# A change to a kernel

A Trainium2 kernel in raw Bass. Each change is traced through the code before it is run; then its result is given, and at the end why.

## The inputs

From the reference program:

~~~python
kernel_name = 'mk_conv_seq_d4_conv_nchw256_r4_36d872'
~~~

The reference program's inputs, by name, type and shape:

~~~text
x: float32 [4, 64, 16, 16]
L0_conv_Wq: float32 [32, 64]
L0_conv_bq: float32 [32]
L0_conv_Wk: float32 [32, 64]
L0_conv_bk: float32 [32]
L0_conv_Wv: float32 [64, 64]
L0_conv_bv: float32 [64]
L1_conv_Wf: float32 [8, 64]
L1_conv_bf: float32 [8]
L1_conv_Wg: float32 [8, 64]
L1_conv_bg: float32 [8]
L1_conv_Wh: float32 [64, 64]
L1_conv_bh: float32 [64]
L1_conv_gamma: float32 [1]
L2_conv_Wq: float32 [64, 64]
L2_conv_Wk: float32 [64, 64]
L2_conv_Wv: float32 [64, 64]
L2_conv_gamma: float32 [1]
L3_conv_gn_w: float32 [64]
L3_conv_gn_b: float32 [64]
L3_conv_qkv_w: float32 [192, 64]
L3_conv_qkv_b: float32 [192]
L3_conv_proj_w: float32 [64, 64]
L3_conv_proj_b: float32 [64]
L3_conv_gproj_w: float32 [64, 64]
L3_conv_gproj_b: float32 [64]
~~~

## The kernel

This version passes the check below. Parts that the changes do not touch are left out, as marked.

~~~python
from contextlib import ExitStack
import numpy as np
import concourse.bass as bass
from concourse import mybir
B, C, N = 4, 64, 256
PAIRS = 2
P = 128
HALF = N // 2
HID0 = 32
HID1 = 8
HEADS, HD = 8, 8
GROUP = 2
# ... lines 13 to 15 left out
QUAD = 32
MAXROW = KINDS3 * HD
HPG = P // QUAD
EPS = 1e-5
VALUES0 = 4
GROUPS = [
    [("w0", P), ("cols", 16)],
    [("ident", P), ("w1", P), ("wv1", P), ("vb1", P)],
    [("nq2", P), ("nk2", P), ("wv2", P), ("gavg", P)],
    [("wq3", P), ("wk3", P), ("wv3", P), ("wg3", P), ("wp3", P)],
    [("wv0", P)],
]
COLS = ["b0", "b1", "bv0", "gamma1", "gamma2", "bq3", "bk3", "ones_rows",
        "gn_w", "gn_b", "proj_b", "gproj_b", "minus_ones_rows", "bv3"]
# ... lines 30 to 38 left out
def conv_attention_chain(nc: bass.Bass, x: bass.AP, pack: bass.AP, out: bass.AP):
# ... lines 40 to 44 left out
    R = range(PAIRS)
    UNITS = 4 * PAIRS
    with ExitStack() as ctx:
        def sb(name, shape, dt=f32):
            return ctx.enter_context(nc.sbuf_tensor(name, shape, dt))
        def pair_sb(name, shape, dt=f32):
            return [sb(f"{name}{p}", shape, dt) for p in R]
        def pair_sem(name):
            return [ctx.enter_context(nc.semaphore(f"{name}{p}")) for p in R]
        W = sb("W", [P, width])
        def w(name):
            a, n = where[name]
            return W[:, a:a + n]
        def col(name):
            a = where["cols"][0] + COLS.index(name)
            return W[:, a:a + 1]
        ident = w("ident")
        ident_r = sb("ident_r", [P, P], f32r)
        idle = sb("idle", [P, N], f32r)
        one_rows = sb("one_rows", [P, P])
        feature_bias = sb("feature_bias", [P, 2])
        X = pair_sb("X", [P, N])
        Qs = pair_sb("Q", [P, N])
        K0s = pair_sb("K0", [2 * HID0, N])
        A2 = sb("A2", [P, P])
        V = pair_sb("V", [P, 2, P])
        VS = pair_sb("VS", [P, 2, P])
        NM = [[sb(f"NM{p}{b}", [P, 2]) for b in range(2)] for p in R]
        SUM = pair_sb("SUM", [P, 2, 2])
        RS = pair_sb("RS", [P, 2, 2])
        RB = pair_sb("RB", [P, N])
        ATT = pair_sb("ATT", [P, N])
        E = [[sb(f"E{p}{b}", [P, 2, N]) for b in range(2)] for p in R]
# ... lines 78 to 84 stand in the diff
        KH, KL = pair_sb("KH", [P, N], f32r), pair_sb("KL", [P, N], f32r)
        sel = {k: sb(f"sel_{k}", [P, 2, HEADS, QUAD], f32r) for k in ("qh", "ql", "kh", "kl")}
        QKS = [sb(f"QKS{i}", [P, 2, N], f32r) for i in range(4)]
# ... lines 88 to 94 stand in the diff
        ON = pair_sb("ON", [P, 2, 2, C])
        OT = pair_sb("OT", [P, N])
        Y = pair_sb("Y", [P, N])
        PS = [ctx.enter_context(nc.psum_tensor(f"PS{p}", [P, 2048], f32)) for p in R]
        bank_a = [PS[p][:, 0:512] for p in R]
        bank_b = [PS[p][:, 512:1024] for p in R]
        bank_c = [PS[p][:, 1024:1536] for p in R]
        bank_d = [PS[p][:, 1536:2048] for p in R]
        s_low, s_high = PS[0][:, 0:1024], PS[1][:, 1024:2048]
# ... lines 104 to 112 stand in the diff
        prep_vector = ctx.enter_context(nc.semaphore("prep_vector"))
        ones_set = ctx.enter_context(nc.semaphore("ones_set"))
        idle_set = ctx.enter_context(nc.semaphore("idle_set"))
        prep_pool = ctx.enter_context(nc.semaphore("prep_pool"))
        q_made, k_made, v_made = pair_sem("q_made"), pair_sem("k_made"), pair_sem("v_made")
        q_out, k_out, v_out = pair_sem("q_out"), pair_sem("k_out"), pair_sem("v_out")
        a2_made = ctx.enter_context(nc.semaphore("a2_made"))
        a2_out = ctx.enter_context(nc.semaphore("a2_out"))
# ... lines 121 to 130 left out
        x_new = pair_sem("x_new")
        stat = pair_sem("stat")
        group_mean, rstd, xn_out, gfeat_made = (pair_sem(n) for n in
                                                ("group_mean", "rstd", "xn_out", "gfeat_made"))
        q_high, q_low, k_high, k_low = (pair_sem(n) for n in ("q_high", "q_low", "k_high", "k_low"))
        stacked, stack_out, scores3, maxima3, max_high, max_parts = (
            ctx.enter_context(nc.semaphore(n)) for n in
            ("stacked", "stack_out", "scores3", "maxima3", "max_high", "max_parts"))
        aug_made, aug_out, scores_t, exps3, mixed3 = (
            ctx.enter_context(nc.semaphore(n)) for n in
            ("aug_made", "aug_out", "scores_t", "exps3", "mixed3"))
# ... lines 142 to 147 stand in the diff
        y_out, stored = pair_sem("y_out"), pair_sem("stored")
        def rows_of_maxima(u):
            return AUGW[u % 2][:, :, :].rearrange("q h (j r) -> q h j r", r=QUAD)
        def t_of(u, two):
            return t_late if two == 1 and u >= 6 else t_banks
        def mix_of(u):
            if u == 6:
# ... lines 155 to 165 stand in the diff
            for p in R:
                sp.dma_start(X[p][:, :], x_pairs[p]).then_inc(x_loaded[p], 16)
            for g, (a, z) in enumerate(spans):
                if g not in (0, VALUES0):
                    sp.dma_start(W[:, a:z], pack[:, a:z]).then_inc(w_loaded[g], 16)
            for p in R:
# ... lines 172 to 178 left out
        def _(pool):
            pool.memset(one_rows[:, :], 1.0).then_inc(ones_set, 1)
            for p in R:
                pool.memset(AUGW[p][:, :, :].bitcast(f32), 0.0).then_inc(prep_pool, 1)
                pool.memset(VA[p][:, :, :, :, :], 0.0).then_inc(prep_pool, 1)
# ... lines 184 to 187 left out
            for p in R:
                pool.memset(VA[p].rearrange("t h b e r -> t (h b e) r")[:, :, HD:HD + 1], 1.0)\
                    .then_inc(prep_pool, 1)
            pool.wait_ge(w_loaded[1], 16)
            pool.tensor_copy(ident_r[:, :], ident).then_inc(prep_pool, 1)
            fold = ident.rearrange("p (b h d) -> p b h d", b=2, d=HD)
            for side, low in (("q", Q_LOW), ("k", K_LOW)):
                for kind in range(KINDS3):
                    part = side + ("l" if kind in low else "h")
# ... lines 197 to 203 stand in the diff
                rows, maxima_u = rows_of_maxima(u), NM3[u % 2][:, :, :]
                pool.wait_ge(maxima3, 2 * u + 2)
                if u >= 2:
                    pool.wait_ge(aug_made, u - 1)
                pool.tensor_copy(rows[:, :, :, MAXROW], maxima_u).then_inc(max_high, 1)
                pool.wait_ge(max_high, u + 1)
# ... lines 210 to 218 stand in the diff
        def _(pe):
            def keep_clock(n, bank):
                for _ in range(n):
                    pe.matmul(bank[:, 0:N], idle[:, 0:P], idle[:, :], start=True, stop=True)
            def halves(t, rows, half):
                return t[rows, half * HALF:(half + 1) * HALF]
# ... lines 225 to 233 stand in the diff
                                   start=True, stop=True)
                mm.then_inc(v_made[p], 1)
            def values1(p):
                if p == 0:
                    pe.wait_ge(ones_set, 1)
                for half in range(2):
                    to = bank_c[p][:, N + half * P:N + (half + 1) * P]
                    pe.matmul(to, one_rows[:, :], w("vb1"), start=True, stop=False)
                    mm = pe.matmul(to, X[p][:, half * HALF:(half + 1) * HALF], w("wv1"),
                                   start=False, stop=True)
                mm.then_inc(v_made[p], 1)
            def spread_reciprocals(layer, p):
# ... lines 246 to 248 left out
                elif layer == 2:
                    pe.wait_ge(rows_out[1 - p], 1 + p)
                for half in range(2):
                    at = p * N + half * HALF
                    for b in range(2):
                        mm = pe.matmul(bank_d[1][b * C:(b + 1) * C, at:at + HALF],
                                       RS[p][:, b, half:half + 1].broadcast_to([P, C]),
                                       ident, start=True, stop=True)
                mm.then_inc(rows_made[p], 1)
            def project(layer, p):
# ... lines 259 to 262 left out
                else:
                    if p == 0:
                        pe.wait_ge(w_loaded[layer], 16)
                    pe.wait_ge(x_new[p], layer)
# ... lines 267 to 269 left out
                pe.matmul(bank_a[p][:, 0:N], lhs, X[p][:, :], start=True, stop=True)\
                    .then_inc(q_made[p], 1)
            def query_key_product():
                pe.wait_ge(w_loaded[2], 16)
                pe.matmul(bank_d[0][:, 0:P], w("nq2"), w("nk2"), start=True, stop=True)\
                    .then_inc(a2_made, 1)
            def out_bias_product():
                pe.wait_ge(w_loaded[3], 16)
                pe.matmul(bank_d[0][:, P:P + 1], w("wp3"), col("bv3"), start=True,
                          stop=True).then_inc(out_bias_made, 1)
            def score(layer, p):
# ... lines 281 to 284 left out
                rhs = X[p] if layer == 2 else K0s[p]
                size = C if layer == 2 else QUAD
                for half in range(2):
                    for b in range(2):
                        rows = slice(b * size, (b + 1) * size)
                        bank = (bank_a, bank_b)[b][p]
                        mm = pe.matmul(bank[:, half * N:(half + 1) * N], halves(lhs, rows, half),
                                       rhs[rows, :], start=True, stop=True)
                        if half == 1:
                            mm.then_inc(scores[p], 1)
            def turn(layer, b, p):
                bank = (bank_a, bank_b)[b][p]
# ... lines 297 to 299 left out
                for m in range(2):
                    for n in range(2):
                        tp = pe.transpose(bank[:, m * N + n * HALF:m * N + (n + 1) * HALF],
                                          E[p][b][:, n, m * HALF:(m + 1) * HALF], ident)
                tp.then_inc(turned[p], 1)
            def mix(layer, p):
                pe.wait_ge(v_out[p], layer + 1)
# ... lines 307 to 310 left out
                for m in range(2):
                    for b in range(2):
                        mm = pe.matmul(bank_c[p][b * C:(b + 1) * C, 0:N],
                                       lhs[:, m, b * C:(b + 1) * C], rhs[b][:, m, :],
                                       start=(m == 0), stop=(m == 1))
# ... lines 316 to 346 stand in the diff
                        pe.wait_ge(high[p], 1)
                        pe.wait_ge(low[p], 1)
                    for part, t in (("h", hi), ("l", lo)):
                        lhs = sel[side + part][:, b, g * HPG:(g + 1) * HPG, :]
                        mm = pe.matmul(stack_bank[:, i * N:(i + 1) * N],
                                       lhs.rearrange("c h r -> c (h r)"), t[p][:, :],
                                       start=(part == "h"), stop=(part == "l"))
# ... lines 354 to 367 stand in the diff
                        at = (j % 2) * 2 * N + half * N
                        mm = pe.matmul(bank[:, at:at + N],
                                       QKS[u % 4][rows, 0, half * HALF:(half + 1) * HALF],
                                       QKS[u % 4][rows, 1, :], start=True, stop=True)
# ... lines 372 to 384 stand in the diff
                pe.wait_ge(aug_out, u + 1)
                if u == 0 and two == 0:
                    pe.wait_ge(turned_out[1], 2)
                    pe.wait_ge(turned_out1[1], 2)
                elif u == 6 and two == 1:
                    pe.wait_ge(maxima3, 2 * UNITS)
                elif u == 7:
                    pe.wait_ge(exps3, 13 + two)
                else:
                    pe.wait_ge(exps3, 2 * u + two)
                for m in range(2):
                    for j in (2 * two, 2 * two + 1):
                        rows = slice(j * QUAD, (j + 1) * QUAD)
                        at = (j % 2) * 2 * N + m * N
                        mm = pe.matmul(t_of(u, two)[:, at:at + N],
                                       QKS[u % 4][rows, 1, m * HALF:(m + 1) * HALF],
                                       QSA[u % 2][rows, :], start=True, stop=True)
                mm.then_inc(scores_t, 1)
            def mix3(u):
# ... lines 404 to 430 stand in the diff
                    pe.wait_ge(exps3, 15)
                bank = (stack_bank, turn_bank, turn_bank, turn_late)[batch]
                for g in groups:
                    for half in range(2):
                        at = (2 * g + half) * P
                        tp = pe.transpose(bank[:, at:at + P],
                                          OS[batch % 2][:, g, half * HALF:(half + 1) * HALF], ident)
# ... lines 438 to 444 stand in the diff
                for half in range(2):
                    tp = pe.transpose(bank[:, half * HALF:(half + 1) * HALF],
                                      ON[p][:, half, :, :].rearrange("q b c -> q (b c)"), ident)
                tp.then_inc(back_made, 1)
            def out3(p):
                pe.wait_ge(ot_out, p + 1)
                bank = (stack_bank, back_late)[p]
                pe.matmul(bank[:, 0:N], w("wp3"), OT[p][:, :], start=True, stop=True)\
                    .then_inc(proj_made, 1)
# ... lines 454 to 466 stand in the diff
            mix(0, 0)
            query_key_product()
            turn(0, 0, 1)
            project(1, 0)
            turn(0, 1, 1)
# ... lines 472 to 481 left out
            values(2, X[0], 0)
# ... lines 483 to 490 left out
            keep_clock(4, bank_b[0])
            turn(2, 0, 1)
            values(2, X[1], 1)
# ... lines 494 to 496 left out
            keep_clock(6, bank_b[0])
            project3(0)
            mix(2, 1)
            stack(0)
            values(3, XN[0], 0)
            score3(0, 0)
# ... lines 503 to 567 stand in the diff
            turn3(3, (0,), 4)
# ... lines 569 to 575 stand in the diff
            back3(1)
            keep_clock(3, spare_late)
            out3(1)
        @block.scalar
        def _(act):
            def queries(layer, p):
                if layer == 0 and p == 0:
                    act.wait_ge(w_loaded[0], 16)
                act.wait_ge(q_made[p], layer + 1)
                if layer < 2:
                    rows = slice(0, 2 * HID0)
                    act.activation(Qs[p][rows, :], bank_a[p][rows, 0:N], ACT.Identity,
                                   bias=col(f"b{layer}")[rows, :]).then_inc(q_out[p], 1)
                else:
                    act.activation(Qs[p][:, :], bank_a[p][:, 0:N], ACT.Copy).then_inc(q_out[p], 1)
            def product_out():
                act.wait_ge(a2_made, 1)
                act.activation(A2[:, :], bank_d[0][:, 0:P], ACT.Copy).then_inc(a2_out, 1)
            def values_copy(layer, p):
                act.wait_ge(v_made[p], layer + 1)
                act.activation(V[p][:, :, :].rearrange("t h c -> t (h c)"), bank_c[p][:, 0:N],
                               ACT.Copy).then_inc(v_out[p], 1)
            def exponents(layer, b, p):
                bank = (bank_a, bank_b)[b][p]
                act.wait_ge(maxima[p], 2 * layer + b + 1)
                for half in range(2):
                    e = act.activation(E[p][b][:, half, :], bank[:, half * N:(half + 1) * N],
                                       ACT.Exp, bias=NM[p][b][:, half:half + 1],
                                       accum_out=SUM[p][:, b, half:half + 1])
                e.then_inc(exps[p], 1)
            def reciprocals_copy(layer, p):
                act.wait_ge(rows_made[p], layer // 2 + 1)
                act.activation(RB[p][:, :], bank_d[1][:, p * N:(p + 1) * N], ACT.Copy)\
                    .then_inc(rows_out[p], 1)
            def turned_copy(layer, p):
                act.wait_ge(turned[p], 2 * (layer // 2) + 1)
                act.activation(ET[p][0][:, :, :].rearrange("m h n -> m (h n)"), bank_a[p][:, :],
# ... lines 613 to 619 stand in the diff
                act.activation(QH[p][:, :], q3_banks[p], ACT.Identity, bias=col("bq3"))\
                    .then_inc(q_high[p], 1)
            def values3(p):
# ... lines 623 to 630 stand in the diff
                if u >= 4:
                    act.wait_ge(scores_t, 2 * u - 6)
                act.activation(QKS[u % 4][:, :, :].rearrange("r i n -> r (i n)"), stack_bank[:, :],
# ... lines 634 to 652 stand in the diff
                    .then_inc(ot_out, 1)
            for g in (0, VALUES0):
                a, z = spans[g]
                act.dma_start(W[:, a:z], pack[:, a:z]).then_inc(w_loaded[g], 16)
            act.preload_act_table(ACT.Exp)
# ... lines 658 to 685 left out
            turned_copy(2, 1)
            values_copy(2, 1)
            reciprocals_copy(2, 1)
            high_parts(0)
            stack_copy(0)
# ... lines 691 to 722 stand in the diff
        def _(dve):
            dve.memset(idle[:, :].bitcast(f32), 0.0).then_inc(idle_set, 1)
            dve.wait_ge(w_loaded[0], 16)
            for i, name in enumerate(("bk3", "proj_b")):
                dve.scalar_tensor_tensor(feature_bias[:, i:i + 1], col("gproj_b"), 0.1, col(name),
                                         ALU.mult, ALU.add).then_inc(prep_vector, 1)
            def keys(layer, p):
                rows = slice(2 * HID0, 4 * HID0)
                dve.wait_ge(q_made[p], layer + 1)
                dve.tensor_scalar(K0s[p][:, :], bank_a[p][rows, 0:N], col(f"b{layer}")[rows, :],
                                  None, ALU.add).then_inc(k_out[p], 1)
            def row_maxima(layer, b, p):
                bank = (bank_a, bank_b)[b][p]
                dve.wait_ge(scores[p], 2 * layer + b + 1)
                dve.tensor_reduce(NM[p][b][:, :], bank.rearrange("r (h c) -> r h c", h=2), AX.X,
# ... lines 738 to 741 left out
            def scale_values(p):
                dve.wait_ge(v_made[p], 2)
                dve.wait_ge(recips[p], 2)
                dve.tensor_tensor(
                    VS[p].rearrange("t h (b c) -> t h b c", b=2),
                    bank_c[p][:, N:2 * N].rearrange("t (h b c) -> t h b c", h=2, b=2),
                    RS[p].rearrange("t b h -> t h b").unsqueeze(3).broadcast_to([P, 2, 2, C]),
                    ALU.mult).then_inc(v_out[p], 1)
            def turned_copy(layer, p):
                dve.wait_ge(turned[p], 2 * (layer // 2) + 2)
                dve.tensor_copy(ET[p][1][:, :, :].rearrange("m h n -> m (h n)"), bank_b[p][:, :])\
                    .then_inc(turned_out1[p], 1)
            def residual(layer, p):
                dve.wait_ge(mixed[p], layer + 1)
                if layer == 1:
                    dve.scalar_tensor_tensor(X[p][:, :], bank_c[p][:, 0:N], col("gamma1"),
                                             X[p][:, :], ALU.mult, ALU.add).then_inc(x_new[p], 1)
                    return
                dve.wait_ge(rows_out[p], layer // 2 + 1)
                dve.tensor_tensor(ATT[p][:, :], bank_c[p][:, 0:N], RB[p][:, :], ALU.mult)\
                    .then_inc(attended[p], 1)
                dve.wait_ge(attended[p], layer // 2 + 1)
                dve.scalar_tensor_tensor(X[p][:, :], ATT[p][:, :],
                                         col("bv0" if layer == 0 else "gamma2"), X[p][:, :],
                                         ALU.add if layer == 0 else ALU.mult, ALU.add)\
                    .then_inc(x_new[p], 1)
            def small(p, n, ins):
                ins.then_inc(stat[p], 1)
                dve.wait_ge(stat[p], n)
            def statistics(p):
                dve.wait_ge(x_new[p], 3)
                small(p, 1, dve.bn_stats(ST6[p][:, :], X[p][:, :]))
                small(p, 2, dve.bn_aggr(MV[p][:, :], ST6[p][:, :]))
# ... lines 775 to 790 stand in the diff
                dve.tensor_scalar(XN[p][:, :], X[p][:, :], m[:, 4:5], m[:, 5:6], ALU.mult,
                                  ALU.subtract).then_inc(xn_out[p], 1)
            def out_bias():
                dve.wait_ge(out_bias_made, 1)
                dve.wait_ge(prep_vector, 2)
                dve.tensor_tensor(feature_bias[:, 1:2], bank_d[0][:, P:P + 1],
                                  feature_bias[:, 1:2], ALU.add).then_inc(prep_vector, 1)
            def global_feature(p):
                m = GM[p]
                dve.wait_ge(gfeat_made[p], 1)
# ... lines 801 to 807 stand in the diff
                dve.wait_ge(q_high[p], 1)
                dve.scalar_tensor_tensor(QL[p][:, :], q3_banks[p], col("bq3"),
                                         QH[p][:, :].bitcast(f32), ALU.add, ALU.subtract)\
# ... lines 811 to 816 stand in the diff
            def maxima_of(u, two):
                dve.wait_ge(scores3, 2 * u + two + 1)
# ... lines 819 to 842 stand in the diff
                for_groups = slice(2 * groups[0], 2 * groups[-1] + 2)
                bank = (stack_bank, turn_bank, turn_bank, turn_late)[batch]
                src = bank.rearrange("q (x j r) -> q x j r", x=4, r=QUAD)[:, for_groups]
                dve.reciprocal(R3[batch % 2][:, for_groups, :], src[:, :, :, HD]).then_inc(recips3, 1)
                dve.wait_ge(recips3, n)
                for g in groups:
                    to = ON[p][:, :, b, g * HPG * HD:(g + 1) * HPG * HD]
                    rows = slice(2 * (g - groups[0]), 2 * (g - groups[0]) + 2)
                    d = dve.tensor_tensor(
                        to.rearrange("q h (j d) -> q h j d", d=HD), src[:, rows, :, 0:HD],
                        R3[batch % 2][:, 2 * g:2 * g + 2, :].unsqueeze(3)
                        .broadcast_to([P, 2, HPG, HD]), ALU.mult)
                d.then_inc(on_out, 1)
            def result(p):
                dve.wait_ge(proj_made, p + 1)
                dve.scalar_tensor_tensor(Y[p][:, :], (stack_bank, back_late)[p][:, 0:N],
                                         GM[p][:, 1:2], X[p][:, :], ALU.add, ALU.add)\
# ... lines 860 to 888 left out
            turned_copy(2, 0)
            row_maxima(2, 0, 1)
            row_maxima(2, 1, 1)
            residual(2, 0)
            statistics(0)
# ... lines 894 to 900 stand in the diff
            residual(2, 1)
            statistics(1)
# ... lines 903 to 918 stand in the diff
            maxima_of(4, 0)
            add_max_rows(3)
            maxima_of(4, 1)
            maxima_of(5, 0)
            add_max_rows(4)
            maxima_of(5, 1)
# ... lines 925 to 938 stand in the diff
            result(0)
            result(1)
def packed(i):
    where, _, width = places()
    pack = np.zeros((P, width), np.float32)
# ... lines 944 to 950 left out
    def column(name, v):
# ... lines 952 to 965 left out
    both("wg3", i["L3_conv_gproj_w"].T)
# ... lines 967 to 973 left out
    column("b0", np.concatenate([np.tile(i["L0_conv_bq"], 2), np.tile(i["L0_conv_bk"], 2)]))
# ... lines 975 to 978 left out
    column("bv0", np.tile(i["L0_conv_bv"], 2))
    column("gamma1", i["L1_conv_gamma"][0])
    column("gamma2", i["L2_conv_gamma"][0])
    column("bq3", np.tile(qkv_b[0:C], 2))
    column("bk3", np.tile(qkv_b[C:2 * C], 2))
    column("bv3", np.tile(qkv_b[2 * C:], 2))
    for name, v in (("gn_w", i["L3_conv_gn_w"]), ("gn_b", i["L3_conv_gn_b"]),
                    ("proj_b", i["L3_conv_proj_b"]), ("gproj_b", i["L3_conv_gproj_b"])):
        column(name, np.tile(v, 2))
    rows = np.arange(P)
    ones = (rows % QUAD == MAXROW) | (rows % QUAD == MAXROW + 1)
    column("ones_rows", ones)
    column("minus_ones_rows", -1.0 * ones)
    put("ident", np.eye(P))
    put("gavg", (rows[:, None] // GROUP == rows[None, :] // GROUP) / GROUP)
# ... lines 994 to 1005 left out
~~~

## The check

Each version is built for the chip and then run in the instruction-level simulator with its race detector on. The run must end, and the outputs must be finite and agree with the reference within bounds. A version can fail by a data race, a semaphore race, a deadlock, NaN or inf, wrong values, a read of memory that it has not written, or a refusal by the build. The simulator fills memory that was never written with NaN and refuses most reads of bytes that still belong to an earlier tile. The race detector takes semaphore waits and drains, with what follows from them, as order. Queue order serves between TensorE's matmuls and transposes, except in the row-tile case below; on another engine it does not order a compute instruction's write after an earlier compute instruction's read, whatever the distance. It also counts as data races, when nothing orders them, two engines on one PSUM bank and 32-partition quadrant, reads included; two matmuls from different row tiles of one tiling mode into one bank and quadrant; and two Pool instructions in which different Q7 cores both read or both write the same 16 partitions, the cores being counted from each operand's start partition. A wait on an engine's compute instruction covers its earlier compute instructions. Most reads of SBUF or PSUM bytes last written under another tensor's name are refused, padding included.

## Change 1, to the kernel above

~~~diff
--- before.py
+++ after.py
@@ -78,7 +78,7 @@
         ET = [[sb(f"ET{p}{b}", [P, 2, N]) for b in range(2)] for p in R]
         ST6 = pair_sb("ST6", [P, 6])
         MV = pair_sb("MV", [P, 2])
-        GM = pair_sb("GM", [P, 8])
+        GM = pair_sb("GM", [P, 9])
         half_pow = sb("half_pow", [P, 1])
         XN = pair_sb("XN", [P, N])
         QH, QL = pair_sb("QH", [P, N], f32r), pair_sb("QL", [P, N], f32r)
@@ -88,7 +88,7 @@
         QSA = [sb(f"QSA{i}", [P, N], f32r) for i in range(2)]
         NM3 = [sb(f"NM3{i}", [P, 2, HPG]) for i in range(2)]
         AUGW = [sb(f"AUGW{i}", [P, 2, P], f32r) for i in range(2)]
-        E3 = [sb(f"E3{i}", [P, HPG, 2, N]) for i in range(2)]
+        E3 = [sb(f"E3{i}", [P, HPG, 2, N]) for i in range(3)]
         VA = pair_sb("VA", [P, 2, 2, HEADS, QUAD])
         OS = [sb(f"OS{i}", [P, 2, N]) for i in range(2)]
         R3 = [sb(f"R3{i}", [P, 4, HPG]) for i in range(2)]
@@ -104,9 +104,11 @@
         t_banks, mix_bank, turn_bank = PS[1][:, 0:1024], bank_c[0], bank_a[0]
         stack_bank = bank_d[0]
         t_late = PS[1][:, 1024:2048]
-        k3_banks = [bank_b[0][:, 0:N], bank_c[1][:, 0:N]]
-        q3_banks = [bank_a[0][:, 0:N], mix_bank[:, 0:N]]
-        v3_banks = [bank_c[0][:, 0:N], bank_d[1][:, N:2 * N]]
+        row_bank = mix_bank[:, N:2 * N]
+        k3_banks = [bank_b[0][:, 0:N], stack_bank[:, 0:N]]
+        q3_banks = [bank_a[0][:, 0:N], stack_bank[:, N:2 * N]]
+        v3_bank = mix_bank[:, 0:N]
+        mean_banks = [stack_bank, mix_bank]
         turn_late, back_late, spare_late = bank_b[1], bank_c[1], bank_d[1]
         x_loaded = pair_sem("x_loaded")
         w_loaded = [ctx.enter_context(nc.semaphore(f"w_loaded{g}")) for g in range(len(GROUPS))]
@@ -142,6 +144,7 @@
         o_out, o_out_v, turned3, recips3, on_out = (
             ctx.enter_context(nc.semaphore(n))
             for n in ("o_out", "o_out_v", "turned3", "recips3", "on_out"))
+        second_norm = ctx.enter_context(nc.semaphore("second_norm"))
         out_bias_made = ctx.enter_context(nc.semaphore("out_bias_made"))
         back_made, ot_out, proj_made = (
             ctx.enter_context(nc.semaphore(n)) for n in ("back_made", "ot_out", "proj_made"))
@@ -155,11 +158,9 @@
                 return bank_b[0][:, 0:N]
             if u == 7:
                 return bank_a[1][:, 0:N]
-            return mix_bank[:, u % 2 * N:(u % 2 + 1) * N]
-        def score_banks(u, two):
-            if u == 0 and two == 1:
-                return t_banks
-            return s_low if two == 0 or u < 2 else s_high
+            return mix_bank[:, 0:N]
+        def score_bank(two):
+            return (s_low, s_high)[two]
         block = ctx.enter_context(nc.Block())
         @block.sync
         def _(sp):
@@ -197,7 +198,7 @@
                     pool.tensor_copy(sel[part][:, :, :, kind * HD:(kind + 1) * HD], fold)\
                         .then_inc(prep_pool, 1)
             def group_rstd(p):
-                pool.wait_ge(stat[p], 5)
+                pool.wait_ge(stat[p], (5, 6)[p])
                 pool.tensor_tensor(GM[p][:, 3:4], GM[p][:, 2:3], half_pow[:, :], ALU.pow)\
                     .then_inc(rstd[p], 1)
             def parts_of_maxima(u):
@@ -210,9 +211,26 @@
                 pool.tensor_tensor(rows[:, :, :, MAXROW + 1], maxima_u,
                                    rows[:, :, :, MAXROW].bitcast(f32), ALU.subtract)\
                     .then_inc(max_parts, 1)
+            def second_factors():
+                m = GM[1]
+                pool.wait_ge(rstd[1], 1)
+                pool.tensor_tensor(m[:, 4:5], m[:, 3:4], col("gn_w"), ALU.mult)\
+                    .then_inc(second_norm, 1)
+                pool.wait_ge(second_norm, 1)
+                pool.tensor_scalar(m[:, 5:6], m[:, 8:9], m[:, 4:5], col("gn_b"), ALU.mult,
+                                   ALU.subtract).then_inc(second_norm, 1)
+            def second_normalised():
+                m = GM[1]
+                pool.wait_ge(second_norm, 2)
+                pool.tensor_scalar(m[:, 6:7], MV[1][:, 0:1], m[:, 4:5], m[:, 5:6], ALU.mult,
+                                   ALU.subtract).then_inc(second_norm, 1)
+                pool.tensor_scalar(XN[1][:, :], X[1][:, :], m[:, 4:5], m[:, 5:6], ALU.mult,
+                                   ALU.subtract).then_inc(xn_out[1], 1)
             group_rstd(0)
             group_rstd(1)
+            second_factors()
             parts_of_maxima(0)
+            second_normalised()
             for u in range(1, UNITS):
                 parts_of_maxima(u)
         @block.tensor
@@ -225,9 +243,9 @@
             def values(layer, tokens, p):
                 if layer == 0:
                     pe.wait_ge(w_loaded[VALUES0], 16)
-                bank = v3_banks[p] if layer == 3 else bank_c[p][:, 0:N]
+                bank = v3_bank if layer == 3 else bank_c[p][:, 0:N]
                 if layer == 3 and p == 1:
-                    pe.wait_ge(stat[1], 10)
+                    pe.wait_ge(stat[1], 8)
                 for half in range(2):
                     mm = pe.matmul(bank[:, half * P:(half + 1) * P],
                                    tokens[:, half * HALF:(half + 1) * HALF], w(f"wv{layer}"),
@@ -316,31 +334,32 @@
                 mm.then_inc(mixed[p], 1)
             def group_means(p):
                 pe.wait_ge(stat[p], 2)
-                pe.matmul(bank_d[p][:, 0:2], w("gavg"), MV[p][:, :], start=True, stop=True)\
+                if p == 1:
+                    pe.wait_ge(v_out[0], 4)
+                pe.matmul(mean_banks[p][:, 0:2], w("gavg"), MV[p][:, :], start=True, stop=True)\
                     .then_inc(group_mean[p], 1)
             def project3(p):
                 if p == 0:
                     pe.wait_ge(w_loaded[3], 16)
-                pe.wait_ge(stat[p], 8)
-                pe.matmul(bank_d[p][:, 0:1], w("wg3"), GM[p][:, 6:7], start=True, stop=True)\
+                    pe.wait_ge(stat[0], 8)
+                else:
+                    pe.wait_ge(second_norm, 3)
+                    pe.wait_ge(stack_out, 4)
+                pe.matmul(mean_banks[p][:, 0:1], w("wg3"), GM[p][:, 6:7], start=True, stop=True)\
                     .then_inc(gfeat_made[p], 1)
                 pe.wait_ge(xn_out[p], 1)
                 pe.matmul(k3_banks[p], w("wk3"), XN[p][:, :], start=True, stop=True)\
                     .then_inc(k_made[p], 1)
-                if p == 1:
-                    pe.wait_ge(v_out[0], 4)
                 pe.matmul(q3_banks[p], w("wq3"), XN[p][:, :], start=True, stop=True)\
                     .then_inc(q_made[p], 1)
             def stack(u):
                 p, b, g = u // 4, u // 2 % 2, u % 2
                 if u == 0:
                     pe.wait_ge(prep_pool, PREPARED)
-                elif u < 3:
+                else:
                     pe.wait_ge(stack_out, u)
-                else:
-                    pe.wait_ge(aug_out, u - 2)
-                    if u == 3:
-                        keep_clock(2, stack_bank)
+                if u == 4:
+                    pe.wait_ge(q_low[1], 1)
                 for i, side, hi, lo, high, low in ((1, "k", KH, KL, k_high, k_low),
                                                    (0, "q", QH, QL, q_high, q_low)):
                     if u % 4 == 0:
@@ -354,14 +373,11 @@
                 mm.then_inc(stacked, 1)
             def score3(u, two):
                 pe.wait_ge(stack_out, u + 1)
-                if u == 2 and two == 1:
-                    pe.wait_ge(k_low[1], 1)
-                    pe.wait_ge(v_out[1], 4)
-                elif u in (1, 2):
-                    pe.wait_ge(maxima3, 2 * u - 1 + 2 * two if u == 1 else 4)
-                elif u > 2:
+                if u > 0:
                     pe.wait_ge(maxima3, 2 * u - 1 + two)
-                bank = score_banks(u, two)
+                elif two == 1:
+                    pe.wait_ge(x_new[1], 3)
+                bank = score_bank(two)
                 for half in range(2):
                     for j in (2 * two, 2 * two + 1):
                         rows = slice(j * QUAD, j * QUAD + MAXROW)
@@ -372,13 +388,14 @@
                 mm.then_inc(scores3, 1)
             def max_rows(u):
                 pe.wait_ge(max_parts, u + 1)
-                if u + 2 < UNITS:
-                    pe.wait_ge(stack_out, u + 3)
-                else:
-                    pe.wait_ge(aug_out, u)
-                    pe.wait_ge(on_out, 1)
+                if u == 1:
+                    pe.wait_ge(stat[1], 8)
+                elif u == 2:
+                    pe.wait_ge(v_out[1], 4)
+                elif u > 2:
+                    pe.wait_ge(o_out, u - 2)
                 for half in range(2):
-                    mm = pe.matmul(stack_bank[:, half * HALF:(half + 1) * HALF],
+                    mm = pe.matmul(row_bank[:, half * HALF:(half + 1) * HALF],
                                    AUGW[u % 2][:, half, :], ident_r[:, :], start=True, stop=True)
                 mm.then_inc(aug_made, 1)
             def score_t(u, two):
@@ -404,27 +421,27 @@
                 p, b, g = u // 4, u // 2 % 2, u % 2
                 pe.wait_ge(exps3, 2 * u + 2)
                 pe.wait_ge(v_out[p], 4)
-                if u == 0:
-                    pe.wait_ge(q_low[1], 1)
-                if u in (2, 4):
-                    pe.wait_ge(o_out, u // 2)
+                if u < 6:
+                    pe.wait_ge(aug_out, u + 3)
+                if 0 < u < 6:
+                    pe.wait_ge(o_out, u)
                 if u == 6:
                     pe.wait_ge(maxima3, 2 * UNITS - 1)
                 for m in range(2):
                     for j in range(HPG):
                         mm = pe.matmul(mix_of(u)[j * QUAD:(j + 1) * QUAD, :],
-                                       VA[p][:, m, b, g * HPG + j, :], E3[u % 2][:, j, m, :],
+                                       VA[p][:, m, b, g * HPG + j, :], E3[u % 3][:, j, m, :],
                                        start=(m == 0), stop=(m == 1))
                 mm.then_inc(mixed3, 1)
             def turn3(batch, groups, n):
+                if n != 4:
+                    pe.wait_ge(o_out, (2, 4, 5, 0, 6)[n - 1])
                 if n in (3, 4):
                     pe.wait_ge(o_out_v, n - 2)
-                else:
-                    pe.wait_ge(o_out, (1, 2, 3)[n // 2])
-                if n in (2, 3, 5):
+                if n in (3, 5):
                     pe.wait_ge(on_out, n - 1)
                 if n == 1:
-                    pe.wait_ge(aug_out, 6)
+                    pe.wait_ge(stack_out, UNITS)
                 if n == 2:
                     pe.wait_ge(maxima3, 2 * UNITS - 1)
                 if n == 4:
@@ -438,7 +455,6 @@
                 tp.then_inc(turned3, 1)
             def back3(p):
                 pe.wait_ge(on_out, (2, 5)[p])
-                pe.wait_ge(aug_out, UNITS)
                 bank = (stack_bank, back_late)[p]
                 if p == 1:
                     pe.wait_ge(exps3, 2 * UNITS)
@@ -454,13 +470,13 @@
             pe.wait_ge(idle_set, 1)
             keep_clock(9, bank_d[0])
             project(0, 0)
-            keep_clock(3, bank_d[0])
             project(0, 1)
             score(0, 0)
+            keep_clock(2, bank_d[0])
             score(0, 1)
             values(0, X[0], 0)
             values(0, X[1], 1)
-            keep_clock(3, bank_d[0])
+            keep_clock(4, bank_d[0])
             turn(0, 0, 0)
             turn(0, 1, 0)
             spread_reciprocals(0, 0)
@@ -503,65 +519,62 @@
             score3(0, 1)
             stack(1)
             group_means(1)
-            keep_clock(4, bank_c[1])
+            keep_clock(4, bank_b[1])
             score3(1, 0)
             stack(2)
-            keep_clock(6, bank_c[1])
+            keep_clock(6, bank_b[1])
+            score3(1, 1)
             max_rows(0)
-            keep_clock(4, bank_c[1])
+            stack(3)
+            keep_clock(2, bank_b[1])
             score_t(0, 0)
+            score3(2, 0)
             project3(1)
-            score3(1, 1)
+            score3(2, 1)
             score_t(0, 1)
+            max_rows(1)
             values(3, XN[1], 1)
-            stack(3)
-            score3(2, 0)
-            max_rows(1)
-            pe.wait_ge(q_low[1], 1)
-            keep_clock(4, mix_bank)
             score_t(1, 0)
-            score3(2, 1)
+            score3(3, 0)
+            score3(3, 1)
+            max_rows(2)
             stack(4)
-            keep_clock(2, mix_bank)
             score_t(1, 1)
-            score3(3, 0)
             mix3(0)
-            max_rows(2)
-            score3(3, 1)
             score_t(2, 0)
-            stack(5)
             score3(4, 0)
             score3(4, 1)
+            max_rows(3)
+            stack(5)
             score_t(2, 1)
-            max_rows(3)
             mix3(1)
             score_t(3, 0)
-            stack(6)
             score3(5, 0)
             score3(5, 1)
+            max_rows(4)
+            stack(6)
             score_t(3, 1)
-            max_rows(4)
             mix3(2)
             score_t(4, 0)
-            stack(7)
             score3(6, 0)
             score3(6, 1)
+            max_rows(5)
+            stack(7)
             score_t(4, 1)
-            max_rows(5)
             mix3(3)
             score_t(5, 0)
-            turn3(0, (0, 1), 1)
             score3(7, 0)
             score3(7, 1)
+            max_rows(6)
+            turn3(0, (0, 1), 1)
             score_t(5, 1)
-            max_rows(6)
             mix3(4)
             score_t(6, 0)
-            mix3(5)
             score_t(6, 1)
             max_rows(7)
             turn3(1, (0, 1), 2)
             score_t(7, 0)
+            mix3(5)
             score_t(7, 1)
             mix3(6)
             turn3(2, (0, 1), 3)
@@ -569,7 +582,6 @@
             mix3(7)
             back3(0)
             pe.wait_ge(exps3, 2 * UNITS)
-            keep_clock(1, spare_late)
             turn3(3, (1,), 5)
             out3(0)
             keep_clock(2, spare_late)
@@ -613,7 +625,9 @@
                                ACT.Copy).then_inc(turned_out[p], 1)
             def high_parts(p):
                 act.wait_ge(k_made[p], 1)
-                act.wait_ge(stat[p], 9)
+                act.wait_ge(stat[p], (9, 7)[p])
+                if p == 1:
+                    act.wait_ge(q_made[1], 4)
                 act.activation(KH[p][:, :], k3_banks[p], ACT.Identity, bias=GM[p][:, 2:3])\
                     .then_inc(k_high[p], 1)
                 act.wait_ge(q_made[p], 4)
@@ -623,8 +637,10 @@
                 act.wait_ge(v_made[p], 4)
                 if p == 0:
                     act.wait_ge(prep_pool, PREPARED)
+                else:
+                    act.wait_ge(aug_out, 2)
                 act.activation(VA[p].rearrange("t h b e r -> t (h b) e r")[:, :, :, 0:HD],
-                               v3_banks[p].rearrange("t (x e d) -> t x e d", e=HEADS, d=HD),
+                               v3_bank.rearrange("t (x e d) -> t x e d", e=HEADS, d=HD),
                                ACT.Copy).then_inc(v_out[p], 1)
             def stack_copy(u):
                 act.wait_ge(stacked, u + 1)
@@ -634,19 +650,16 @@
                                ACT.Identity, bias=col("ones_rows")).then_inc(stack_out, 1)
             def exps_t(u, two):
                 act.wait_ge(scores_t, 2 * u + two + 1)
-                if u >= 2:
-                    act.wait_ge(mixed3, u - 1)
+                if u >= 3:
+                    act.wait_ge(mixed3, u - 2)
                 act.activation(
-                    E3[u % 2][:, 2 * two:2 * two + 2, :, :].rearrange("k j m q -> k (j m q)"),
+                    E3[u % 3][:, 2 * two:2 * two + 2, :, :].rearrange("k j m q -> k (j m q)"),
                     t_of(u, two)[:, :], ACT.Exp, scale=float(HD) ** -0.5).then_inc(exps3, 1)
-            def o_copy(batch):
-                act.wait_ge(mixed3, 2 * batch + 2)
-                if batch == 3:
-                    act.wait_ge(turned3, 2)
-                    act.activation(OS[1][:, 1, :], mix_of(7), ACT.Copy).then_inc(o_out, 1)
-                else:
-                    act.activation(OS[batch][:, :, :].rearrange("r g q -> r (g q)"), mix_bank[:, :],
-                                   ACT.Copy).then_inc(o_out, 1)
+            def o_copy(u):
+                act.wait_ge(mixed3, u + 1)
+                if u >= 4:
+                    act.wait_ge(turned3, u // 2 - 1)
+                act.activation(OS[u // 2 % 2][:, u % 2, :], mix_of(u), ACT.Copy).then_inc(o_out, 1)
             def ot_copy(p):
                 act.wait_ge(back_made, p + 1)
                 act.activation(OT[p][:, :], (stack_bank, back_late)[p][:, 0:N], ACT.Copy)\
@@ -691,32 +704,35 @@
             values3(0)
             stack_copy(1)
             stack_copy(2)
+            stack_copy(3)
             exps_t(0, 0)
             high_parts(1)
             exps_t(0, 1)
-            stack_copy(3)
             values3(1)
             exps_t(1, 0)
             stack_copy(4)
             exps_t(1, 1)
+            o_copy(0)
             exps_t(2, 0)
             stack_copy(5)
             exps_t(2, 1)
-            o_copy(0)
+            o_copy(1)
             exps_t(3, 0)
             stack_copy(6)
             exps_t(3, 1)
+            o_copy(2)
             exps_t(4, 0)
             stack_copy(7)
             exps_t(4, 1)
-            o_copy(1)
+            o_copy(3)
             exps_t(5, 0)
             exps_t(5, 1)
+            o_copy(4)
             exps_t(6, 0)
             exps_t(6, 1)
             exps_t(7, 0)
             exps_t(7, 1)
-            o_copy(3)
+            o_copy(7)
             ot_copy(0)
             ot_copy(1)
         @block.vector
@@ -775,16 +791,19 @@
             def group_variance(p):
                 m = GM[p]
                 dve.wait_ge(group_mean[p], 1)
-                dve.tensor_tensor(m[:, 0:1], MV[p][:, 0:1], bank_d[p][:, 0:1], ALU.subtract)\
+                if p == 1:
+                    dve.tensor_copy(m[:, 8:9], mean_banks[1][:, 0:1]).then_inc(stat[1], 1)
+                dve.tensor_tensor(m[:, 0:1], MV[p][:, 0:1], mean_banks[p][:, 0:1], ALU.subtract)\
                     .then_inc(stat[p], 1)
-                small(p, 4, dve.tensor_scalar(m[:, 7:8], bank_d[p][:, 1:2], EPS, None, ALU.add))
-                small(p, 5, dve.scalar_tensor_tensor(m[:, 2:3], m[:, 0:1], m[:, 0:1], m[:, 7:8],
+                small(p, 4 + p, dve.tensor_scalar(m[:, 7:8], mean_banks[p][:, 1:2], EPS, None,
+                                                  ALU.add))
+                small(p, 5 + p, dve.scalar_tensor_tensor(m[:, 2:3], m[:, 0:1], m[:, 0:1], m[:, 7:8],
                                                      ALU.mult, ALU.add))
-            def normalise(p):
-                m = GM[p]
+            def normalise():
+                p, m = 0, GM[0]
                 dve.wait_ge(rstd[p], 1)
                 small(p, 6, dve.tensor_tensor(m[:, 4:5], m[:, 3:4], col("gn_w"), ALU.mult))
-                small(p, 7, dve.scalar_tensor_tensor(m[:, 5:6], bank_d[p][:, 0:1], m[:, 4:5],
+                small(p, 7, dve.scalar_tensor_tensor(m[:, 5:6], mean_banks[p][:, 0:1], m[:, 4:5],
                                                      col("gn_b"), ALU.mult, ALU.subtract))
                 dve.scalar_tensor_tensor(m[:, 6:7], MV[p][:, 0:1], m[:, 4:5], m[:, 5:6],
                                          ALU.mult, ALU.subtract).then_inc(stat[p], 1)
@@ -801,7 +820,7 @@
                 if p == 0:
                     dve.wait_ge(prep_vector, 3)
                 for column, i in ((2, 0), (1, 1)):
-                    dve.scalar_tensor_tensor(m[:, column:column + 1], bank_d[p][:, 0:1], 0.1,
+                    dve.scalar_tensor_tensor(m[:, column:column + 1], mean_banks[p][:, 0:1], 0.1,
                                              feature_bias[:, i:i + 1], ALU.mult, ALU.add)\
                         .then_inc(stat[p], 1)
             def low_queries(p):
@@ -811,6 +830,8 @@
                     .then_inc(q_low[p], 1)
             def low_keys(p):
                 dve.wait_ge(k_high[p], 1)
+                if p == 1:
+                    dve.wait_ge(q_high[1], 1)
                 dve.scalar_tensor_tensor(KL[p][:, :], k3_banks[p], GM[p][:, 2:3],
                                          KH[p][:, :].bitcast(f32), ALU.add, ALU.subtract)\
                     .then_inc(k_low[p], 1)
@@ -819,24 +840,21 @@
                 if u >= 2:
                     dve.wait_ge(max_parts, u - 1)
                 to = NM3[u % 2][:, :, 2 * two:2 * two + 2].rearrange("q h j -> q j h")
-                dve.tensor_reduce(to, score_banks(u, two).rearrange("q (j h k) -> q j h k", j=2, h=2),
+                dve.tensor_reduce(to, score_bank(two).rearrange("q (j h k) -> q j h k", j=2, h=2),
                                   AX.X, ALU.max, negate=True).then_inc(maxima3, 1)
             def add_max_rows(u):
                 dve.wait_ge(aug_made, u + 1)
+                if u == 1:
+                    dve.wait_ge(v_made[1], 4)
                 if u >= 2:
                     dve.wait_ge(scores_t, 2 * u - 2)
-                dve.scalar_tensor_tensor(QSA[u % 2][:, :], stack_bank[:, 0:N], col("minus_ones_rows"),
+                dve.scalar_tensor_tensor(QSA[u % 2][:, :], row_bank, col("minus_ones_rows"),
                                          QKS[u % 4][:, 0, :].bitcast(f32), ALU.add, ALU.add)\
                     .then_inc(aug_out, 1)
-            def o_copy2():
-                dve.wait_ge(mixed3, 6)
-                dve.wait_ge(turned3, 1)
-                dve.tensor_copy(OS[0][:, :, :].rearrange("r g q -> r (g q)"), mix_bank[:, :])\
-                    .then_inc(o_out_v, 1)
-            def o_copy3():
-                dve.wait_ge(mixed3, 7)
-                dve.wait_ge(turned3, 2)
-                dve.tensor_copy(OS[1][:, 0, :], mix_of(6)).then_inc(o_out_v, 1)
+            def o_copy_v(u):
+                dve.wait_ge(mixed3, u + 1)
+                dve.wait_ge(turned3, u // 2 - 1)
+                dve.tensor_copy(OS[u // 2 % 2][:, u % 2, :], mix_of(u)).then_inc(o_out_v, 1)
             def divide3(batch, groups, n):
                 p, b = divmod(batch, 2)
                 dve.wait_ge(turned3, n)
@@ -894,7 +912,7 @@
             reciprocals(2, 1)
             group_variance(0)
             turned_copy(2, 1)
-            normalise(0)
+            normalise()
             global_feature(0)
             low_keys(0)
             low_queries(0)
@@ -903,16 +921,15 @@
             maxima_of(0, 0)
             group_variance(1)
             maxima_of(0, 1)
-            normalise(1)
+            maxima_of(1, 0)
             add_max_rows(0)
-            maxima_of(1, 0)
+            maxima_of(1, 1)
             global_feature(1)
-            maxima_of(1, 1)
+            maxima_of(2, 0)
+            maxima_of(2, 1)
+            add_max_rows(1)
             low_keys(1)
             low_queries(1)
-            add_max_rows(1)
-            maxima_of(2, 0)
-            maxima_of(2, 1)
             maxima_of(3, 0)
             add_max_rows(2)
             maxima_of(3, 1)
@@ -925,14 +942,14 @@
             maxima_of(6, 0)
             add_max_rows(5)
             maxima_of(6, 1)
-            divide3(0, (0, 1), 1)
             maxima_of(7, 0)
             add_max_rows(6)
             maxima_of(7, 1)
-            o_copy2()
+            divide3(0, (0, 1), 1)
             add_max_rows(7)
             divide3(1, (0, 1), 2)
-            o_copy3()
+            o_copy_v(5)
+            o_copy_v(6)
             divide3(2, (0, 1), 3)
             divide3(3, (0,), 4)
             divide3(3, (1,), 5)
~~~

### Trace

1. Hunks in diff order.
- GM widens to 9 columns and E3 goes from 2 to 3 buffers.
- `row_bank` becomes the upper half of bank_c[0]. k3/q3 of pair 1 move to stack_bank (bank_d[0]), `v3_bank` to mix_bank's lower half, and `mean_banks` to bank_d[0]/bank_c[0].
- Semaphore `second_norm` is new. `mix_of(u<6)` always uses mix_bank[:,0:N]. score3 halves use s_low/s_high.
- Pool takes over pair 1's normalisation.
- Waits change in values, group_means, project3, stack, score3, max_rows, mix3, turn3 and back3. keep_clock targets move and the PE order changes.
- ACT has one `o_copy` per unit, and DVE has `o_copy_v(5)` and `o_copy_v(6)`.
- DVE group_variance gains a copy to column 8, and DVE is reordered.

2. Space. E3 grows by 4*2*256*4 = 8192 bytes per partition. The printed buffers sum to about 120 KiB, far below 208 KiB. PSUM is unchanged.

3. Early keep_clock calls. `keep_clock(2, bank_d[0])` between the two scores and the 4 after values write bank_d[0]. Its first reader, `product_out`, waits for a2_made, which a later PE instruction raises. Nothing reads it earlier in the printed order.

4. stat counts for pair 1. small 1 and 2, column 8 copy -> 3, subtraction -> 4, `small(p, 4 + p)` = 5, then 6. Pool waits for (5, 6)[1] = 6. global_feature raises 7 and 8. ACT waits for 7, and values/max_rows(1) wait for 8. The counts agree, and all increments are DVE's.

5. Pool arithmetic. `second_factors` writes m4 (second_norm 1), waits, and writes m5 = m8*m4 - gn_b (2). `second_normalised` waits for 2, then writes m6 and XN[1]. The old DVE form gave the same expressions. All operands are SBUF, so Pool's lack of a PSUM port is respected through column 8. Is W's column group loaded for Pool? DVE waited for w_loaded[0] and Pool waited for stat[1], so it follows. All operands start at partition 0, so each core stays on its own partitions. global_feature(1) overwrites m2 after gfeat_made, which follows second_norm 3, hence Pool's read.

6. Bank_c[0], first users. values(3, XN[0]) writes it and values3(0) reads it. group_means(1) has `pe.wait_ge(v_out[0], 4)`. Could max_rows(0) meet group_variance(1)'s reads? It waits for max_parts 1, which needs maxima3 2; maxima_of(0,1) stands after group_variance(1) on DVE, so the reads are covered. project3(1)'s gfeat matmul follows score_t(0,0), which waited for aug_out 1, so add_max_rows(0) has read.

7. max_rows(1) waits for stat[1] 8. values(3, XN[1]) then writes the lower half. DVE add_max_rows(1) waits for v_made[1] 4 (three earlier values plus this), so no matmul is still writing. ACT values3(1) waits for aug_out 2, so DVE is out. max_rows(2) waits for v_out[1] 4. The chain PE, DVE, ACT, PE is complete.

8. Steady state. max_rows(u) waits for o_out u-2, then DVE add_max_rows(u), then mix3(u-2) waits for aug_out u+1, then o_copy(u-2).
- mix3(0): aug_out 3; o_copy(0) gives o_out 1; max_rows(3) waits for 1.
- mix3(3): aug_out 6 and o_out 3; max_rows(6) waits for 4.
- Last: max_rows(7) waits for 5, and mix3(5) for aug_out 8 and o_out 5. o_copy_v(5) reads after mixed3 6, with no later mix_bank writer.

9. stack_bank with pair 1's k and q. project3(1) waits for stack_out 4. ACT high_parts(1) waits for q_made[1] 4, so the q matmul is finished. DVE low_keys(1) waits for q_high[1], so ACT has left. stack(4) waits for q_low[1]. The q matmul's start clears bits, not the k data, as the Trainium skill's PSUM page states.

10. Score banks. score3(0,1) enters bank_c[1]/bank_d[1] after x_new[1] 3; residual(2,1) waited for mixed and rows_out, so readers of both banks are done. Later uses wait for 2u-1+two: (1,1) -> 2, (4,0) -> 7, (7,1) -> 14. score_t(6,1) enters s_high after maxima3 16.

11. keep_clock on bank_b[1]: is its old reader turned_copy(2,1) done? That DVE copy stands before residual(2,1), whose x_new[1] was waited for. The last two keep_clock matmuls and score_t(0,0), row tile 1, write bank_b[1] with queue order only. The former has K=128 and spans all row groups, so these are not two row tiles of one tiling mode. The Trainium skill's TensorE page has matmuls starting and completing in program order. This is the least comfortable pair.

12. E3 with three slots. exps_t(3) waits for mixed3 1, exps_t(5) for 3, exps_t(7) for 5; slot u%3 was last read by mix3(u-3). PE issues mix3(4) before score_t(7,0), so no cycle forms. QKS reuse: stack_copy(4) needs scores_t 2 and stack_copy(7) needs 8, both issued earlier.

13. Circular waits near pair 1. project3(1) needs Pool's second_normalised, after parts_of_maxima(0), which needs score3(0,0) and (0,1), both earlier. It needs stack_out 4, and ACT's stack_copy(3) now stands before exps_t(0,0). exps_t(0,1) stands after high_parts(1), and project3(1) does not need it. values3(1) needs add_max_rows(1), behind maxima_of(2,1); score3(2,1) and max_rows(1) are issued. Middle: score3(6,0) needs stack_out 7, stack_copy(6) follows exps_t(3,0), and score_t(3,0) precedes. These orders all advance.

14. Tail. turn3 n=1 waits for o_out 2 and stack_out 8; add_max_rows no longer touches stack_bank. n=2 waits for o_out 4 and maxima3 15. n=3 waits for o_out 5, o_out_v 1 and on_out 2. n=4 waits for o_out_v 2, with the exps3 15 line kept. n=5 waits for o_out 6, reached by o_copy(7), and on_out 4. OS slots: o_copy(4) and o_copy_v(5) wait for turned3 1; o_copy_v(6) and o_copy(7) wait for 2. Slots match batches 2 and 3. R3[0] is rewritten after turned3 3, which follows on_out 2, so the earlier reads are ordered.

15. Removed waits. back3 loses aug_out 8, but DVE's last stack_bank reader is divide3(0), covered by on_out 2. turn3 n=2 loses on_out 1; it writes turn_bank while divide3(0) reads stack_bank, a different bank. max_rows loses its stack_out waits because it left that bank. The removed spare_late keep_clock carried no wait.

16. Weighing. No printed access lacks an order, the counts are reachable, and Pool's formulas match. The riskiest new access is the three-engine sharing of mix_bank around values3(1), closed by `dve.wait_ge(v_made[1], 4)` and `act.wait_ge(aug_out, 2)`. The remaining doubt is step 11. The forecast is a pass.

Verdict before the run: it passes the check (chance of passing: 84 in 100).

### Result

The version passed the check. It also gave the right result on a Trainium2 chip.

## Why change 1 passed

A near version failed with a data race:

~~~text
PsumBankConflict: PSUM bank conflict (core 0): Activation READ(PS0) and the earlier PE WRITE(PS0) both use PSUM bank 3, partitions 0-31, and nothing orders them: the earlier instruction is PE instruction #209 and engine Activation is only synchronized with PE instructions through #208.
Prior Instruction I-431 :  PE Matmult out=[dt.float32@PS0_set+1792:[[2048, 128], [1, 256]]] in=[dt.float32@XN1_set:[[256, 128], [1, 256]], dt.float32@W_set+1168:[[1936, 128], [1, 128]]] start_tensor_calc=True stop_tensor_calc=True tile_size=(128, 128) tile_position=(0, 0)  update:S[q_made1]++1
[cut]
~~~

From that version to this one:

~~~diff
--- before.py
+++ after.py
@@ -359,4 +359,6 @@
                 else:
                     pe.wait_ge(stack_out, u)
+                if u == 4:
+                    pe.wait_ge(q_low[1], 1)
                 for i, side, hi, lo, high, low in ((1, "k", KH, KL, k_high, k_low),
                                                    (0, "q", QH, QL, q_high, q_low)):
@@ -625,4 +627,6 @@
                 act.wait_ge(k_made[p], 1)
                 act.wait_ge(stat[p], (9, 7)[p])
+                if p == 1:
+                    act.wait_ge(q_made[1], 4)
                 act.activation(KH[p][:, :], k3_banks[p], ACT.Identity, bias=GM[p][:, 2:3])\
                     .then_inc(k_high[p], 1)
~~~

The place that breaks most easily is the new home of pair 1's keys and queries. `k3_banks[1]` is `stack_bank[:, 0:N]` and `q3_banks[1]` is `stack_bank[:, N:2 * N]`, two halves of one PSUM bank. Before the change they lay in `bank_c[1]` and `mix_bank`, so a copy of the keys could run while the query matmul wrote.

`high_parts(1)` now holds `act.wait_ge(q_made[1], 4)` before it reads the keys. The near version lacked it. Its message names the PE write at `PS0_set+1792`, which is 1536 + 256, the query half, with `update:S[q_made1]++1`. ACT was ordered only through #208, likely the key matmul behind `k_made[1]`; the write is #209. The reading instruction is cut off; it is likely the `KH[p]` activation.

The other added wait, `pe.wait_ge(q_low[1], 1)` in `stack(4)`, guards the next use. The "k" side comes first with i = 1, so it writes `stack_bank[:, N:2 * N]`, where the queries still lie. The near run did not show that fault separately: not run.

The deciding rule is that two engines may not use one PSUM bank and quadrant unordered, even at disjoint columns. The check, the message and the Trainium skill's PSUM page agree.

The trace in hindsight. Step 9 decided it: it names `q_made[1]` 4, `q_high[1]` and `q_low[1]` as the lines that order the shared bank. It does not say that `stack(4)` writes the query columns first. Step 2 is off in "about 120 KiB": the large printed buffers, with W at the message's 1936 columns, come to about 112 KiB, still far below 208 KiB. The waits recounted in steps 4, 8, 10, 12 and 14 agree with the code. Step 15 is incomplete, since `max_rows` also loses `aug_out` and `on_out` waits; steps 8 and 14 cover the new banks. The pass settles step 11's doubt for the checker, and the chip run gave the right result.

To carry over. When a change packs two matmul results into one PSUM bank, check that the first reader of either half waits for both matmuls, or that the later matmul waits for that reader, and that the next writer of the bank waits for the last reader of either half, whichever half it overwrites first.
